# A change to a kernel

A Trainium2 kernel in raw Bass. Each change is traced through the code before it is run; then its result is given, and at the end why.

## The inputs

The reference program's inputs, by name, type and shape:

~~~text
x: float32 [3125, 64]
src: int32 [100000]
dst: int32 [100000]
edge_attr_32: float32 [100000, 32]
L1_gnn_We: float32 [32, 64]
L1_gnn_be: float32 [64]
L1_gnn_W1: float32 [64, 64]
L1_gnn_b1: float32 [64]
L1_gnn_gamma: float32 [64]
L1_gnn_beta: float32 [64]
L1_gnn_W2: float32 [64, 64]
L1_gnn_b2: float32 [64]
L2_gnn_W: float32 [64, 64]
L2_gnn_b: float32 [64]
L2_gnn_Wr: float32 [64, 64]
L2_gnn_br: float32 [64]
L3_gnn_W: float32 [64, 256]
L3_gnn_att_src: float32 [1, 4, 64]
L3_gnn_att_dst: float32 [1, 4, 64]
L3_gnn_bias: float32 [64]
~~~

## The kernel

This version passes the check below. Parts that the changes do not touch are left out, as marked.

~~~python
from contextlib import ExitStack
import concourse.bass as bass
from concourse import mybir
ALU = mybir.AluOpType
ACT = mybir.ActivationFunctionType
AX = mybir.AxisListType.X
F32 = mybir.dt.float32
F16 = mybir.dt.float16
BF16 = mybir.dt.bfloat16
I32 = mybir.dt.int32
P = 128
LO = 2048.0
class Count:
    def __init__(self, eng, sem):
        self.eng, self.sem, self.n, self.base = eng, sem, 0, 0
    def add(self, ins):
        ins.then_inc(self.sem, 1)
        self.n += 1
        return ins
    def here(self):
        self.eng.wait_ge(self.sem, self.base + self.n)
    def loop(self, i, per):
        self.base, self.n0, self.per = i * per, self.n, per
    def end(self, times):
        assert self.n - self.n0 == self.per, (self.n - self.n0, self.per)
        self.base, self.n = 0, self.n0 + self.per * times
def gnn_kernel(nc, x, dst, edges, We, be, W1, b1, gamma, beta, W2, b2, Wl, bl, Wr, br, Wg, att_s, att_d, bias_g, out):
    N, D = x.shape
    E = dst.shape[0]
    DE = edges.shape[1] - 2
    T = -(-N // P)
    W = 13
    K = 4
    WG = 11
    G = 22
    SLOT = P * K
    NW = W * WG * G
    ROW = 160
    R = E // ROW
    NC = WG * K
    KEY = T * W
    EC = DE + 2
    H = att_s.shape[1]
    TP = T * P
    BL = [(t, min(4, T - t)) for t in range(0, T, 4)]
    NB = len(BL)
    HOPS = 10
    EPS = 1e-5
    LAST = N - (T - 1) * P
    XS = 256.0
    S1 = D + 1
    RB = 6
    NG = 5
    NT = T // NG
    BANKS = ((0, 3, 2, 4, 5), (1, 0, 3, 2, 4), (5, 1, 0, 3, 2), (4, 5, 1, 0, 2), (3, 4, 5, 1, 2))
    EARLY = 15
    SEED = float(0x5F3759DF)
    RING = 3
    SLOTS = 2
    PART = ((0, 0, 6), (1, 2, 6), (1, 6, 13), (2, 5, 13), (3, 9, 13))
    NODES = ((0, 6), (2, 13), (5, 13), (9, 13))
    WIDE = [(T * (b_ - a_) + 1) // 2 * 2 for a_, b_ in NODES]
    OK = [sum(WIDE[:k]) for k in range(K + 1)]
    UNITS = ((0, 3), (3, 6), (6, 9), (9, WG))
    U = 3
    NU = len(UNITS)
    GE = 125
    GC = E // GE
    BIG = 3e38
    GS = H * D + H
    WIDEST = 16.0
    STEEP = 2.0 ** 40
    MOST = 2048.0
    with ExitStack() as ctx:
        def sb(name, shape, dt):
            return ctx.enter_context(nc.sbuf_tensor(name, shape, dt))
        def ps(name, shape, dt=F32):
            return ctx.enter_context(nc.psum_tensor(name, shape, dt))
        def sem(name):
            return ctx.enter_context(nc.semaphore(name))
        starts_d = nc.dram_tensor("starts_d", (256,), I32)
        C = sb("C", [P, T, TP], F16)
# ... lines 83 to 109 left out
        with ExitStack() as built:
            def bb(name, shape, dt):
                return built.enter_context(nc.sbuf_tensor(name, shape, dt))
            iota_p = bb("iota_p", [P, P], F16)
            iota_key = bb("iota_key", [P, OK[K]], F16)
            iota_j = bb("iota_j", [P, W, 2], F16)
            iota_t = bb("iota_t", [P, T, 2], F16)
            woff = bb("woff", [P, WG, K], F32)
            with ExitStack() as search:
                def tb(name, shape, dt):
                    return search.enter_context(nc.sbuf_tensor(name, shape, dt))
# ... lines 121 to 126 left out
                st_i = tb("st_i", [P, 2], I32)
            raw = bb("raw", [P, 2, WG, K, EC], I32)
            ohp = bb("ohp", [P, SLOTS * U, K, P], F16)
            ohk = bb("ohk", [P, SLOTS * U, OK[K]], F16)
            ohj = bb("ohj", [P, 2, W, NC], F16)
            oht = bb("oht", [P, 2, T, NC], F16)
            eahl = bb("eahl", [P, NC, 2 * DE + 1], F16)
            ki = bb("ki", [P, 2, WG, K], I32)
            key2 = bb("key2", [P, 2, WG, K, 2], F16)
            pl2 = bb("pl2", [P, 2, WG, K, 2], F16)
            dl16 = bb("dl16", [P, WG, K], F16)
            kt1 = bb("kt1", [P, WG, K], F16)
            tv16 = bb("tv16", [P, WG, K], F16)
        xs = sb("xs", [P, T, D], F32)
        with ExitStack() as layers:
            def lb(name, shape, dt):
                return layers.enter_context(nc.sbuf_tensor(name, shape, dt))
            GH = lb("GH", [P, 2, T, 2 * D], F16)
            plo = lb("plo", [P, 2, 4, D], F32)
            S = lb("S", [P, 2, 4, D], F32)
            V = lb("V", [P, 2, 4, D], F32)
# ... lines 148 to 152 left out
        F = sb("F", [P, T, 4 * S1], F16)
        FN = sb("FN", [P, T, 2 * S1], F16)
# ... lines 155 to 183 left out
        def gb(n, dt):
            a = place[0]
            place[0] += n * (1 if dt == F16 else 2)
            place[0] += place[0] % 2
            v_ = Cs[:, a:a + n * (1 if dt == F16 else 2)]
            return v_ if dt == F16 else v_.bitcast(dt)
# ... lines 190 to 217 left out
        gh_d = nc.dram_tensor("gh_d", (TP, 2 * D), F16).ap()
        ts_d = nc.dram_tensor("ts_d", (TP, GS), F32).ap()
        td_d = nc.dram_tensor("td_d", (TP, 2 * H), F32).ap()
# ... lines 221 to 234 left out
        s_rows = sem("s_rows")
        s_start = sem("s_start")
        s_startd = sem("s_startd")
        s_startrow = sem("s_startrow")
        s_raw = [sem(f"s_raw{i}") for i in range(2)]
        s_ki = sem("s_ki")
        s_kt = sem("s_kt")
        s_pl = sem("s_pl")
        s_ohj = sem("s_ohj")
        s_oht = sem("s_oht")
        s_oh = sem("s_oh")
        s_deg = sem("s_deg")
        s_ohused = sem("s_ohused")
        s_evict = sem("s_evict")
        s_chk = sem("s_chk")
        s_chks = sem("s_chks")
        s_wsq = sem("s_wsq")
        s_flag = sem("s_flag")
        s_wsqs = sem("s_wsqs")
# ... lines 254 to 260 left out
        AGO = WG
        HALVES = ((0, 6), (6, WG))
        def back(w):
            return RING if w >= RING else max(k for k in range(WG) if k % RING == w) * -1 + WG + w
        def attrs(par, w0, w1_):
            return raw[:, par].bitcast(F32).rearrange("p w k c -> p (w k) c")[:, w0 * K:w1_ * K, 2:]
        def by_act(h, b, t):
            return t % 10 != 8 if h == H - 1 or b in (0, NG - 1) else t % 5 != 3
        def steps(h, b, t):
            return sum(by_act(h_, b_, t_) for h_ in range(H) for b_ in range(NG) for t_ in range(T) if (h_, b_, t_) <= (h, b, t))
        def pairs_of(t0):
            return F[:, t0:t0 + NT, :].rearrange("p t (e l c) -> p (t e) l c", e=2, l=2)
        def unit(h, b, t):
            return (h * NG + b) * T + t
        TURN = {}
# ... lines 276 to 279 left out
        def before(h, b, j):
            mine = TURN[h, b, j]
            same = [n_ for (h_, b_, j_), n_ in TURN.items() if BANKS[b_][j_] == BANKS[b][j] and n_ < mine]
            return max(same) + 1 if same else 0
        def gathered(kk, i=None):
            return (g_gath[2 + (kk - 8) // 4], (kk - 8) % 4) if i is None else (g_gath[kk], i)
# ... lines 286 to 372 left out
        s_degacc = sem("s_degacc")
        s_hi = sem("s_hi")
        s_dif = sem("s_dif")
        s_lo = sem("s_lo")
        s_v = sem("s_v")
        s_g = sem("s_g")
# ... lines 379 to 381 left out
        def _(sp):
# ... lines 383 to 387 left out
            sp.wait_ge(s_startrow, 16)
            def load_half(g, par, half):
                w0, w1_ = HALVES[half]
                _, begins = nc.values_load_multi_w_load_instructions(
                    starts_row[0:1, bass.ds(g * WG + w0, w1_ - w0)], engines=[mybir.EngineType.SP], min_val=0, max_val=E,
                    skip_runtime_bounds_check_because="the starts are counts, and were held to E on the chip, and SLOT edges to no node follow the last one")
                for w, s in enumerate(begins):
                    sp.dma_start(raw[:, par, w0 + w], edges[bass.ds(s, SLOT), :].rearrange("(k p) c -> p k c", p=P)).then_inc(s_raw[par], 16)
            for g in range(2):
                for half in range(2):
                    load_half(g, g, half)
            with sp.Fori(0, G // 2 - 1) as i:
                for par in range(2):
                    g = i * 2 + (2 + par)
                    for half in range(2):
                        sp.wait_ge(s_lo, i * (2 * NU) + (par * NU + 2 * half + 2))
                        load_half(g, par, half)
            sp.wait_ge(s_degacc, 1)
            sp.wait_ge(s_eaev, G)
            sp.wait_ge(s_xpad, 1)
            sp.dma_start(xs[:, 0:T - 1, :], x[0:(T - 1) * P, :].rearrange("(t p) d -> p t d", p=P)).then_inc(s_x, 16)
            sp.dma_start(xs[0:LAST, T - 1, :], x[(T - 1) * P:N, :]).then_inc(s_x, 16)
            for e, a_ in enumerate((att_s, att_d)):
                sp.dma_start(att[:, e], a_.to_broadcast([P, H, D])).then_inc(s_x, 16)
            sp.wait_ge(s_flag, 1)
            dense = sp.value_load(flag[0:1, 0:1], min_val=0, max_val=1)
            def chunks(scan):
                with sp.Fori(0, GC) as ch:
                    sp.wait_ge(g_done, scan * GC + (ch + 1))
                    sp.dma_start(g_raw[0:GE, :], edges[bass.ds(ch * GE, GE), :]).then_inc(g_load, 16)
# ... lines 418 to 420 left out
            def general_hop(kk, par):
                with sp.If(dense == 0):
                    sp.wait_ge(s_gh, kk * NB + NB)
                    sp.dma_start(gh_d.rearrange("(t p) c -> p t c", p=P), GH[:, par]).then_inc(g_tab, 16)
                    sp.wait_ge(g_tab, kk * 16 + 16)
                    sp.sem_inc(g_pad, 1)
                    chunks(kk + 1)
# ... lines 428 to 458 left out
        def _(pool):
# ... lines 460 to 472 left out
            for k in range(K):
                pool.iota(iota_key[:, OK[k]:OK[k + 1]], pattern=[[1, WIDE[k]]], base=T * NODES[k][0], channel_multiplier=0, allow_small_or_imprecise_dtypes=True).then_inc(s_iota, 1)
            pool.iota(iota_j[:], pattern=[[1, W], [0, 2]], base=0, channel_multiplier=0, allow_small_or_imprecise_dtypes=True).then_inc(s_iota, 1)
            pool.iota(iota_t[:], pattern=[[1, T], [0, 2]], base=1, channel_multiplier=0, allow_small_or_imprecise_dtypes=True).then_inc(s_iota, 1)
            pool.iota(woff[:], pattern=[[W, WG], [0, K]], base=0, channel_multiplier=0, allow_small_or_imprecise_dtypes=True).then_inc(s_iota, 1)
            pool.wait_ge(s_rowidx, 1)
            for b in range(2):
                pool.indirect_dma_start(out=rows_i[:, b, :], out_offset=None, in_=dst.rearrange("(r c) -> r c", c=ROW),
                                        in_offset=bass.IndirectOffsetOnAxis(ap=row_i[:, b:b + 1], axis=0)).then_inc(s_rows, 16)
            pool.memset(C[:, :, NW:TP], 0.0).then_inc(s_iota, 1)
            pool.memset(eaT[0:S1, NW:TP], 0.0).then_inc(s_iota, 1)
            pool.memset(eahl[:, :, 2 * DE:2 * DE + 1], 1.0).then_inc(s_iota, 1)
            pool.wait_ge(s_iota, 12)
            pool.wait_ge(s_degacc, 1)
            pool.wait_ge(s_eaev, G)
            pool.memset(xs[:, T - 1, :], 0.0).then_inc(s_xpad, 1)
            pool.wait_ge(s_x, 64)
            def side(kk, b):
                t0, n = BL[b]
                m = kk * NB + b
                pool.wait_ge(s_xcu, m + (1 + (b == 0)))
                pool.tensor_tensor(xc[:, b % 2, 0:n, :], xs[:, t0:t0 + n, :], nrm[:, 3, t0:t0 + n, None].to_broadcast([P, n, D]), ALU.mult).then_inc(s_xc, 1)
            pool.wait_ge(s_flag, 1)
            dense = pool.value_load(flag[0:1, 0:1], min_val=0, max_val=1)
            def general_consts(done):
                pool.iota(g_iota, pattern=[[1, TP]], base=0, channel_multiplier=0, allow_small_or_imprecise_dtypes=True).then_inc(done, 1)
                pool.iota(g_jid, pattern=[[P, T]], base=0, channel_multiplier=1, allow_small_or_imprecise_dtypes=True).then_inc(done, 1)
                pool.memset(g_zero, 0.0).then_inc(done, 1)
                pool.memset(g_one, 1.0).then_inc(done, 1)
                pool.memset(g_ea, 1.0).then_inc(done, 1)
# ... lines 503 to 505 left out
            def general_hop(kk, which):
                with pool.If(dense == 0):
                    pool.wait_ge(g_tab, kk * 16 + 16)
                    pool.sem_inc(g_pad, 1)
                    with pool.Fori(0, GC) as ch:
                        pool.wait_ge(g_load, (kk + 1) * (16 * GC) + (ch * 16 + 16))
                        pool.sem_inc(g_pad, 1)
                        pool.indirect_dma_start(out=g_rows[0:GE, :], out_offset=None, in_=gh_d,
                                                in_offset=bass.IndirectOffsetOnAxis(ap=g_raw[0:GE, 0:1], axis=0)).then_inc(which[0], 16)
# ... lines 515 to 542 left out
            pool.wait_ge(s_am, 1)
            pool.partition_all_reduce(amax[:, 1, :], amax[:, 0, :], P, bass.bass_isa.ReduceOp.max).then_inc(s_A, 1)
            pool.wait_ge(s_flag3, 1)
            dense3 = pool.value_load(flag[0:1, 1:2], min_val=0, max_val=1)
# ... lines 547 to 565 left out
        def _(act):
# ... lines 567 to 575 left out
            WL = 16 * 16
            act.wait_ge(s_iota, 12)
            def positions(i, k):
                par = k % 2
                act.wait_ge(s_kt, i * 2 + (k + 1))
                act.activation(kt1[:], ki[:, 0], ACT.Identity, bias=onesP[:]).then_inc(s_pl, 1)
                act.wait_ge(s_ki, i * 2 + (k + 1))
                act.activation(pl2[:, par], ki[:, 1, :, :, None].to_broadcast([P, WG, K, 2]), ACT.Copy).then_inc(s_pl, 1)
            def high_attrs(i, k, u):
                w0, w1_ = UNITS[u]
                act.wait_ge(s_raw[k % 2], i * (16 * WG) + 16 * WG * (k // 2 + 1))
                act.activation(eahl[:, w0 * K:w1_ * K, 0:DE], attrs(k % 2, w0, w1_), ACT.Copy).then_inc(s_hi, 1)
            def low_attrs(i, k, u):
                w0, w1_ = UNITS[u]
                act.wait_ge(s_dif, i * (2 * NU) + (k * NU + u + 1))
                act.activation(eahl[:, w0 * K:w1_ * K, DE:2 * DE], attrs(k % 2, w0, w1_), ACT.Copy, scale=LO).then_inc(s_lo, 1)
            def evict(i, par, w):
                wi = i * (2 * WG) + (par * WG + w)
                act.wait_ge(s_ohused, wi + (AGO + 1))
                act.activation(C[:, :, bass.ds(wi * W, W)], pk[w % RING][:, 0:KEY].rearrange("p (j t) -> p t j", t=T), ACT.Copy).then_inc(s_evict, 1)
            def build_group(i, par, more):
                for w in range(WG):
                    evict(i, par, w)
                    if w in (0, 3):
                        low_attrs(i, par, 2 + w // 3)
                    if more and w in (6, 9):
                        low_attrs(i, par + 1, w // 3 - 2)
                    if more and w + 1 in [u_[1] for u_ in UNITS]:
                        high_attrs(i, par + 1, [u_[1] for u_ in UNITS].index(w + 1))
                    if more and w == 4:
                        positions(i, par + 1)
                act.activation(eaT[0:S1, bass.ds((i * 2 + par) * (WG * W), WG * W)], pea[par][0:65, 0:WG * W], ACT.Copy).then_inc(s_eaev, 1)
            positions(0, 0)
            for u in range(NU):
                high_attrs(0, 0, u)
            for u in range(2):
                low_attrs(0, 0, u)
            with act.Fori(0, G // 2 - 1) as i:
                for par in range(2):
                    build_group(i, par, True)
            build_group(G // 2 - 1, 0, True)
            build_group(G // 2 - 1, 1, False)
            def low(kk, b, extra=0):
                t0, n = BL[b]
                act.wait_ge(s_agg, kk * NB + (b + 1))
                if isinstance(kk, int) and kk >= 10:
                    if b >= 2 and kk != 11:
                        act.wait_ge(s_o, (kk - 10) // 2 * NB + b - 1)
                    elif kk == 11 and b < 2:
                        act.wait_ge(s_o, NB)
                    else:
                        act.wait_ge(s_free, kk * NB + NB + b - 1 + (b == 0))
                else:
                    act.wait_ge(s_free, kk * NB + (NB + b - 1 + (b == 0)))
                act.activation(plo[:, b % 2, 0:n, :], bank[:, b, 0:n * 2 * D].rearrange("p (t c) -> p t c", c=2 * D)[:, :, D:2 * D], ACT.Copy, scale=1.0 / LO).then_inc(s_plo, 1)
            def root(m, n):
                act.wait_ge(s_var, m + 1)
                act.activation(sd[:, 0:n], mv[:, 0:n, 1], ACT.Sqrt, bias=eps_c[:]).then_inc(s_sd, 1)
            act.wait_ge(s_dmax, 1)
            act.activation(nrm[:, 0:2, :], nrm[:, 2:4, :], ACT.Sqrt).then_inc(s_dsq, 1)
# ... lines 636 to 644 left out
            def l1_take(b):
                t0, n = BL[b]
                act.wait_ge(s_m7, b + 1)
                act.activation(zT[0:D, b % 2, 0:n * P], bank[0:D, 7, 0:n * P], ACT.Copy).then_inc(s_oT, 1)
            def l1_take2(b):
                t0, n = BL[b]
                act.wait_ge(s_h, b + 1)
                act.activation(eaT[0:D, t0 * P:(t0 + n) * P], bank[0:D, b, 0:n * P], ACT.Identity, bias=vecs[:, 0:1]).then_inc(s_hT, 1)
            for b in range(NB + 2):
                if b < NB:
# ... lines 655 to 659 left out
            act.wait_ge(s_bnv, 1)
            act.activation(bnv[:, 2:3], bnv[:, 1:2], ACT.Sqrt, bias=eps_c[0:D, :]).then_inc(s_bnsd, 1)
            act.wait_ge(s_bn, 1)
            for b, (t0, n) in enumerate(BL):
                act.activation(eaT[0:D, t0 * P:(t0 + n) * P], eaT[0:D, t0 * P:(t0 + n) * P], ACT.Relu, bias=bnv[:, 5:6], scale=bnv[:, 4:5]).then_inc(s_relu, 1)
                if b >= 1:
                    root(NB + b - 1, BL[b - 1][1])
# ... lines 667 to 669 left out
            def l2_take(b):
                n = BL[b][1]
                act.wait_ge(s_m7, NB + b + 1)
                act.activation(zT[:, b % 2, 0:n * P], bank[:, 7, 0:n * P], ACT.Copy).then_inc(s_oT, 1)
            def high_x(b):
                t0, n = BL[b]
                act.wait_ge(s_x3, b + 1)
                act.activation(V[:, b % 2, 0:n, :], xs[:, t0:t0 + n, :], ACT.Copy, scale=LO).then_inc(s_xh, 1)
                act.activation(GH[:, 1, t0:t0 + n, 0:D], xs[:, t0:t0 + n, :], ACT.Copy).then_inc(s_xh, 1)
            def turned(b):
                t0, n = BL[b]
                act.wait_ge(s_xt, b + 1)
                act.activation(xT[:, t0 * P:(t0 + n) * P], bank[:, b, 0:n * P], ACT.Copy).then_inc(s_xT, 1)
# ... lines 683 to 694 left out
            act.wait_ge(s_arg, 1)
            act.activation(ex[:], ex[:], ACT.Exp, scale=1.0 / XS).then_inc(s_exp, 1)
            act.wait_ge(s_flag3, 1)
            dense3 = act.value_load(flag[0:1, 1:2], min_val=0, max_val=1)
            with act.If(dense3 == 1):
                act.activation(small[0:1, 62:63], onesP[0:1, :], ACT.Sigmoid)
                act.wait_ge(s_den, 2)
                def high_f(h, g):
                    gi = h * NG + g
                    t0 = g * NT
                    act.wait_ge(s_vx, gi + 1)
                    if h:
                        act.wait_ge(s_Mu, unit(h - 1, NG - 1, t0 + NT - 1) + 1)
                    act.activation(pairs_of(t0)[:, :, 0, 0:D], Vx.rearrange("p t e d -> p (t e) d"), ACT.Copy, scale=1.0 / LO).then_inc(s_fhi, 1)
                    act.activation(F[:, t0:t0 + NT, :].rearrange("p t (a c) -> p t a c", c=S1)[:, :, :, D],
                                   den[:, :, :, h, t0:t0 + NT].rearrange("p e l t -> p t (e l)"), ACT.Copy).then_inc(s_fhi, 1)
                def take(h, b):
                    act.wait_ge(s_Mu, unit(h, b, T - 1) + 1)
                    act.wait_ge(s_post, h * NG + b)
                    for j in range(NT):
                        t = b * NT + j
                        act.activation(r1[:, j], bank[:, BANKS[b][j], 0:2 * S1], ACT.Identity, scale=ex[:, 1, h, t:t + 1]).then_inc(s_c2, 1)
                def copy_nad(blk):
                    act.wait_ge(s_nad, blk + 1)
                    act.activation(nadS, pnad, ACT.Copy).then_inc(s_nads, 1)
                    act.wait_ge(s_nads, blk + 1)
                for h in range(H):
                    for b in range(NG):
# ... lines 723 to 726 left out
                        for t in range(T):
# ... lines 728 to 736 left out
                            if by_act(h, b, t):
                                if mi >= RB:
                                    act.wait_ge(s_Mu, mi - RB + 1)
                                act.activation(Mr[:, mi % RB, :], nadS, ACT.Sigmoid, bias=steep[:, h, t:t + 1], scale=-STEEP / XS).then_inc(s_step, 1)
                take(H - 1, NG - 1)
                act.activation(small[0:1, 63:64], onesP[0:1, :], ACT.Sqrt)
# ... lines 743 to 753 left out
        def _(v):
# ... lines 755 to 763 left out
            for b in range(2):
                c.add(v.tensor_scalar(fs[:], fb[:], wlo[:, b:b + 1], None, ALU.is_lt, ALU.add, accum_out=cnt[:, b:b + 1]))
                c.here()
            c.add(v.tensor_scalar(cnt[:, 2:4], cnt[:, 0:2], -1.0, 0.0, ALU.add, ALU.max))
            c.here()
            v.tensor_copy(row_i[:], cnt[:, 2:4]).then_inc(s_rowidx, 1)
# ... lines 770 to 776 left out
            c.here()
            c.add(v.tensor_scalar(cnt[:, 0:2], cnt[:, 6:8], float(E), None, ALU.min))
            c.here()
            v.tensor_copy(st_i[:], cnt[:, 0:2]).then_inc(s_start, 1)
            def pairs(ap, n):
                return ap.rearrange("p (n e) -> p n e", e=2)[:, None, :, :].to_broadcast([P, n, ap.shape[1] // 2, 2])
            def along(one_hots, ramp, values):
                n = ramp.shape[1]
                v_ = values.rearrange("p w k -> p (w k)").rearrange("p (m e) -> p m e", e=2)[:, None, :, :].to_broadcast([P, n, NC // 2, 2])
                return v.tensor_tensor(one_hots.rearrange("p n (m e) -> p n m e", e=2), ramp[:, :, None, :].to_broadcast([P, n, NC // 2, 2]), v_, ALU.is_equal)
            def keys(i, k, step):
                par = k % 2
                edge = raw[:, par]
                c.here()
                if step == 0:
                    v.wait_ge(s_raw[par], i * (16 * WG) + 16 * WG * (k // 2 + 1))
                    if k:
                        v.wait_ge(s_pl, i * 4 + 2 * k)
                    v.tensor_scalar(ki[:, 0], edge[:, :, :, 0], 7, None, ALU.arith_shift_right).then_inc(s_kt, 1)
                    c.add(v.tensor_tensor(dl16[:], edge[:, :, :, 1], woff[:], ALU.subtract))
                    v.tensor_scalar(ki[:, 1], edge[:, :, :, 0], 127, None, ALU.bitwise_and).then_inc(s_ki, 1)
                elif step == 1:
                    v.wait_ge(s_kt, i * 2 + (k + 1))
                    c.add(v.scalar_tensor_tensor(key2[:, par], dl16[:, :, :, None].to_broadcast([P, WG, K, 2]), float(T), ki[:, 0, :, :, None].to_broadcast([P, WG, K, 2]), ALU.mult, ALU.add))
                    c.add(v.tensor_scalar(woff[:], woff[:], float(W * WG), None, ALU.add))
                    if k:
                        v.wait_ge(s_ohused, i * (2 * WG) + (k - 1) * WG + AGO)
                    along(ohj[:, par], iota_j[:], dl16[:]).then_inc(s_ohj, 1)
                    v.wait_ge(s_pl, i * 4 + (2 * k + 1))
                    c.add(v.scalar_tensor_tensor(tv16[:], dl16[:], W - 0.5, kt1[:], ALU.is_lt, ALU.mult))
                else:
                    along(oht[:, par], iota_t[:], tv16[:]).then_inc(s_oht, 1)
            def rest(i, k, u):
                w0, w1_ = UNITS[u]
                v.wait_ge(s_hi, i * (2 * NU) + (k * NU + u + 1))
                v.tensor_tensor(attrs(k % 2, w0, w1_), attrs(k % 2, w0, w1_), eahl[:, w0 * K:w1_ * K, 0:DE], ALU.subtract).then_inc(s_dif, 1)
            def build_unit(i, par, u):
                w0, w1_ = UNITS[u]
                n = w1_ - w0
                o = u % SLOTS * U
                v.wait_ge(s_ohused, i * (2 * WG) + (par * WG + AGO + (UNITS[u - SLOTS][1] if u >= SLOTS else UNITS[u + SLOTS][1] - WG)))
                for k in range(K):
                    half = WIDE[k] // 2
                    v.tensor_tensor(ohk[:, o:o + n, OK[k]:OK[k + 1]].rearrange("p w (n e) -> p w n e", e=2), pairs(iota_key[:, OK[k]:OK[k + 1]], n),
                                    key2[:, par, w0:w1_, k, None, :].to_broadcast([P, n, half, 2]), ALU.is_equal)
                v.tensor_tensor(ohp[:, o:o + n].rearrange("p w k (n e) -> p (w k) n e", e=2), pairs(iota_p[:], n * K),
                                pl2[:, par, w0:w1_].rearrange("p w k e -> p (w k) e")[:, :, None, :].to_broadcast([P, n * K, P // 2, 2]), ALU.is_equal).then_inc(s_oh, 1)
            def build_group(i, par, more):
                v.wait_ge(s_pl, i * 4 + (2 * par + 2))
                for u in range(NU):
                    build_unit(i, par, u)
                    if u < 2:
                        rest(i, par, u + 2)
                    elif more:
                        rest(i, par + 1, u - 2)
                    if more and u:
                        keys(i, par + 1, u - 1)
            for step in range(3):
                keys(0, 0, step)
            c.here()
            for u in range(2):
                rest(0, 0, u)
            with v.Fori(0, G // 2 - 1) as i:
                c.loop(i, 2 * 4)
                for par in range(2):
                    build_group(i, par, True)
                c.end(G // 2 - 1)
            build_group(G // 2 - 1, 0, True)
            build_group(G // 2 - 1, 1, False)
            v.wait_ge(s_deg, 1)
            v.tensor_copy(dego[:], pdeg[:, 0:T]).then_inc(s_degacc, 1)
            v.sem_inc(s_free, NB)
            WL = 16 * 16
# ... lines 850 to 853 left out
            c.add(v.tensor_reduce(chk[:, 0:1], bank[:, 7, 0:T], AX, ALU.add))
            c.add(v.tensor_scalar(nrm[:, 3, :], bank[:, 7, 0:T], 1.0, None, ALU.max))
            c.add(v.tensor_copy(wlrT[:], bank[:, 7, P:P + D]))
            c.here()
            c.add(v.tensor_scalar(nrm[:, 2, :], dego[:], 1.0, None, ALU.max))
            c.here()
            c.add(v.tensor_scalar(small[:, 0:T], nrm[:, 3, :], MOST, None, ALU.is_gt))
# ... lines 861 to 875 left out
            def ends(done, n_):
                for e in range(2):
                    last = v.tensor_copy(g_sd[0:GE, e:e + 1], g_raw[0:GE, e:e + 1])
                    last.then_inc(done, 1)
            with v.If(dense == 0):
# ... lines 881 to 899 left out
                v.wait_ge(g_close, 2)
                v.tensor_scalar(nrm[:, 3, :], bank[:, 7, 0:T], 1.0, None, ALU.max).then_inc(g_taken, 1)
                v.tensor_scalar(nrm[:, 2, :], dego[:], 1.0, None, ALU.max).then_inc(g_taken, 1)
                v.wait_ge(g_taken, NB + 3)
            v.sem_inc(s_dmax, 1)
            def general_hop(kk):
                with v.If(dense == 0):
                    with v.Fori(0, GC) as ch:
                        v.wait_ge(g_load, (kk + 1) * (16 * GC) + (ch * 16 + 16))
                        v.wait_ge(g_done, (kk + 1) * GC + (ch + 1))
                        v.tensor_copy(g_sd[0:GE, 1:2], g_raw[0:GE, 1:2]).then_inc(g_vH, 1)
                        v.wait_ge(g_vH, kk * GC + (ch + 1))
                        v.tensor_scalar(g_ohd[0:GE, :], g_iota[0:GE, :], g_sd[0:GE, 1:2], None, ALU.is_equal).then_inc(g_oh, 1)
# ... lines 913 to 925 left out
            def cols(row, t0, n):
                return nrm[:, row, t0:t0 + n, None].to_broadcast([P, n, D])
            def split(src, par, t0, n):
                c.here()
                c.add(v.tensor_scalar(GH[:, par, t0:t0 + n, 0:D], src, 1.0 / LO, None, ALU.mult))
                c.here()
                v.scalar_tensor_tensor(GH[:, par, t0:t0 + n, D:2 * D], GH[:, par, t0:t0 + n, 0:D], -LO, src, ALU.mult, ALU.add).then_inc(s_gh, 1)
# ... lines 933 to 938 left out
            def high(b, n):
                return bank[:, b, 0:n * 2 * D].rearrange("p (t c) -> p t c", c=2 * D)[:, :, 0:D]
            def sums(kk, b, frees):
                t0, n = BL[b]
                v.wait_ge(s_plo, kk * NB + (b + 1))
                c.here()
                ins = v.tensor_tensor(S[:, b % 2, 0:n, :], high(b, n), plo[:, b % 2, 0:n, :], ALU.add)
                if frees:
                    ins.then_inc(s_free, 1)
                    v.wait_ge(s_free, kk * NB + (NB + b + 1))
                else:
                    c.add(ins)
                    c.here()
                return S[:, b % 2, 0:n, :]
            def l0_block(kk, b, par):
                t0, n = BL[b]
                s_ = sums(kk, b, True)
                c.add(v.tensor_tensor(s_, s_, cols(2, t0, n), ALU.mult))
                c.here()
                v.wait_ge(s_xc, kk * NB + (b + 1))
                v.wait_ge(s_gh, kk * NB + (NB + b - 1 + (b == 0)))
                v.tensor_tensor(V[:, b % 2, 0:n, :], s_, xc[:, b % 2, 0:n, :], ALU.add).then_inc(s_xcu, 1)
                v.wait_ge(s_xcu, kk * NB + (b + 3))
                split(V[:, b % 2, 0:n, :], par, t0, n)
# ... lines 963 to 1074 left out
            def low_x(b):
                t0, n = BL[b]
                v.wait_ge(s_xh, 2 * b + 2)
                v.scalar_tensor_tensor(GH[:, 1, t0:t0 + n, D:2 * D], GH[:, 1, t0:t0 + n, 0:D], -LO, V[:, b % 2, 0:n, :], ALU.mult, ALU.add).then_inc(s_xl, 1)
# ... lines 1079 to 1142 left out
                def scaled(h, g):
                    gi = h * NG + g
                    t0 = g * NT
                    v.wait_ge(s_xw, gi + 1)
                    if gi:
                        v.wait_ge(s_F, gi)
                    v.tensor_tensor(Vx, pxw.rearrange("p (t d) -> p t d", d=D)[:, :, None, :].to_broadcast([P, NT, 2, D]),
                                    E2[:, :, h, t0:t0 + NT].rearrange("p e t -> p t e")[:, :, :, None].to_broadcast([P, NT, 2, D]), ALU.mult).then_inc(s_vx, 1)
                def low_f(h, g):
                    gi = h * NG + g
                    t0 = g * NT
                    v.wait_ge(s_fhi, 2 * gi + 2)
                    c.add(v.scalar_tensor_tensor(pairs_of(t0)[:, :, 1, 0:D], pairs_of(t0)[:, :, 0, 0:D], -LO, Vx.rearrange("p t e d -> p (t e) d"), ALU.mult, ALU.add))
                    c.here()
                    v.tensor_scalar(FN[:, t0:t0 + NT, :], F[:, t0:t0 + NT, 2 * S1:4 * S1], -1.0, None, ALU.mult).then_inc(s_F, 1)
                def evicted(h, b):
                    for j in range(NT):
                        t = b * NT + j
                        v.wait_ge(s_c2, TURN[h, b, j] + 1)
                        v.scalar_tensor_tensor(r1[:, j], bank[:, BANKS[b][j], 2 * S1:4 * S1], ex[:, 3, h, t:t + 1], r1[:, j], ALU.mult, ALU.add).then_inc(s_ring, 1)
                def post(h, b):
                    t0 = b * NT
                    v.wait_ge(s_ring, TURN[h, b, NT - 1] + 1)
                    c.add(v.scalar_tensor_tensor(q, r1[:, :, S1:2 * S1], 1.0 / LO, r1[:, :, 0:S1], ALU.mult, ALU.add))
                    c.here()
                    c.add(v.tensor_scalar(rd[:], q[:, :, D], 1e-16 * XS, float(H), ALU.add, ALU.mult))
                    c.here()
                    c.add(v.reciprocal(rd[:], rd[:]))
                    c.here()
                    c.add(v.tensor_tensor(q[:, :, 0:D], q[:, :, 0:D], rd[:, :, None].to_broadcast([P, NT, D]), ALU.mult))
                    c.here()
                    v.tensor_tensor(acc[:, t0:t0 + NT, :], acc[:, t0:t0 + NT, :], q[:, :, 0:D], ALU.add).then_inc(s_post, 1)
# ... lines 1175 to 1248 left out
            with v.Else():
# ... lines 1250 to 1263 left out
                with v.Fori(0, GC) as ch:
# ... lines 1265 to 1271 left out
                    with v.Fori(0, T) as t:
# ... lines 1273 to 1276 left out
                        v.wait_ge(g_vM, ch * (4 * T) + (t * 4 + 3))
                        v.tensor_reduce(g_mx, g_val, AX, ALU.max).then_inc(g_vM, 1)
                        v.wait_ge(g_vM, ch * (4 * T) + (t * 4 + 4))
                        v.tensor_tensor(g_nm[:, bass.ds(t, 1), :], g_nm[:, bass.ds(t, 1), :], g_mx[:, None, :], ALU.max).then_inc(g_vM, 1)
                    v.wait_ge(g_vM, ch * (4 * T) + (4 * T + 1))
                    v.sem_inc(g_mxd, 1)
# ... lines 1283 to 1297 left out
                with v.Fori(0, H) as h:
                    with v.Fori(0, GC) as ch:
# ... lines 1300 to 1306 left out
                        v.wait_ge(g_vT, k_ + 3)
                        v.scalar_tensor_tensor(g_w[0:GE, H:2 * H], g_w[0:GE, 0:H], 0.2, g_w[0:GE, 0:H], ALU.mult, ALU.max).then_inc(g_vT, 1)
                        v.wait_ge(g_vT, k_ + 4)
                        v.tensor_tensor(g_w[0:GE, 2 * H:3 * H], g_w[0:GE, H:2 * H], g_rd[0:GE, 0:H], ALU.subtract).then_inc(g_wa, 1)
# ... lines 1311 to 1318 left out
                    for q_ in range(4):
                        a_, z_ = 7 * q_, min(7 * q_ + 7, T)
                        v.tensor_copy(g_num[:, a_:z_, :], bank[:, q_, 0:(z_ - a_) * S1].rearrange("p (t c) -> p t c", c=S1)).then_inc(g_acc, 1)
                    w_ = g_ws[:, 2, :, bass.ds(h, 1)]
# ... lines 1323 to 1339 left out
        def _(pe):
# ... lines 1341 to 1348 left out
            with pe.Fori(0, G // 2) as i:
                for par in range(2):
                    g = i * 2 + par
                    pe.wait_ge(s_ohj, g + 1)
                    pe.wait_ge(s_oht, g + 1)
                    for w in range(WG):
                        wi = g * WG + w
                        r = w % RING
                        o = w % (SLOTS * U)
                        if w in [u_[0] for u_ in UNITS]:
                            u = [u_[0] for u_ in UNITS].index(w)
                            pe.wait_ge(s_lo, g * NU + (u + 1))
                            pe.wait_ge(s_oh, g * NU + (u + 1))
                        pe.wait_ge(s_evict, wi + (1 + AGO - back(w)))
                        if w == 0:
                            pe.matmul(pea[par][0:65, 0:3 * (TP - NW)].rearrange("p (a j) -> p a j", a=3), ident16[:, 0:65], C[:, 0:3, NW:TP], start=True, stop=False)
                        for q_, (k, j0, j1) in enumerate(PART):
                            a_ = OK[k] + T * (j0 - NODES[k][0])
                            pe.matmul(pk[r][:, T * j0:T * j1], ohp[:, o, k], ohk[:, o, a_:a_ + T * (j1 - j0)], start=q_ == 0, stop=q_ == len(PART) - 1)
                        for k, (j0, j1) in enumerate(NODES):
                            ch = w * K + k
                            pe.matmul(pdeg[:, 0:T], ohp[:, o, k], oht[:, par, :, ch], start=False, stop=False)
                            last = pe.matmul(pea[par][0:65, w * W + j0:w * W + j1], eahl[:, ch, :], ohj[:, par, j0:j1, ch], start=False, stop=w == WG - 1 and k == K - 1)
                        last.then_inc(s_ohused, 1)
            pe.matmul(pdeg[:, 0:T], ident16[:], C[:, 0, NW:NW + T], start=False, stop=True).then_inc(s_deg, 1)
            WL = 16 * 16
# ... lines 1375 to 1385 left out
            def zeros(banks, cols_, start, sem_=None):
                for b_ in banks:
                    last = pe.matmul(bank[:, b_, 0:cols_], g_zero[0:1, 0:P], g_zero[0:1, 0:cols_], start=start, stop=not start)
                    if sem_ is not None:
                        last.then_inc(sem_, 1)
                return last
# ... lines 1392 to 1445 left out
            def squares(b):
                if b == 3:
                    pe.wait_ge(s_wsq, 1)
                    pe.matmul(bank[0:1, 7, 0:GS + H], onesP[0:D, :], wsq[0:D, :], start=True, stop=True).then_inc(s_wsqs, 1)
# ... lines 1450 to 1454 left out
            def l1_sum(b):
                t0, n = BL[b]
                pe.wait_ge(s_o, b + 1)
                if b >= 1:
                    pe.wait_ge(s_oT, b)
                pe.matmul(bank[0:D, 7, 0:n * P], weS[:], eaT[0:S1, t0 * P:(t0 + n) * P], start=True, stop=False)
                for j in range(n):
                    last = pe.matmul(bank[0:D, 7, j * P:(j + 1) * P], z[:, b % 2, j, 0:D], ident[:], start=False, stop=j == n - 1)
                last.then_inc(s_m7, 1)
            def l1_up(b):
                t0, n = BL[b]
                pe.wait_ge(s_oT, b + 1)
                pe.matmul(bank[0:D, b, 0:n * P], w1[:], zT[0:D, b % 2, 0:n * P], start=True, stop=True).then_inc(s_h, 1)
            def after1(b):
                if b >= 1:
                    l1_sum(b - 1)
                if b >= 2:
                    l1_up(b - 2)
# ... lines 1473 to 1483 left out
            def l2_turn(b):
                n = BL[b][1]
                pe.wait_ge(s_o, NB + b + 1)
                pe.wait_ge(s_xc, 9 * NB + b + 1)
                pe.wait_ge(s_oT, NB + b)
                for j in range(n):
                    last = pe.matmul(bank[:, 7, j * P:(j + 1) * P], z[:, b % 2, j, :], ident[:], start=j == 0, stop=j == n - 1)
                last.then_inc(s_m7, 1)
            def l2_down(b):
                n = BL[b][1]
                pe.wait_ge(s_oT, NB + b + 1)
                for j in range(n):
                    last = pe.matmul(bank[:, b, j * D:(j + 1) * D], zT[:, b % 2, j * P:(j + 1) * P], wlrT[:], start=j == 0, stop=j == n - 1)
                last.then_inc(s_y, 1)
            def l3_turn(b):
                t0, n = BL[b]
                pe.wait_ge(s_xl, b + 1)
                for j in range(n):
                    last = pe.matmul(bank[:, b, j * P:(j + 1) * P], GH[:, 1, t0 + j, :], ident16[:], start=j == 0, stop=j == n - 1)
                last.then_inc(s_xt, 1)
            def after2(b):
                if b >= 1:
                    l2_turn(b - 1)
                if b >= 2:
                    l2_down(b - 2)
                if b >= 4:
                    l3_turn(b - 4)
# ... lines 1511 to 1528 left out
                def xw(h, g, blk):
                    gi = h * NG + g
                    if gi:
                        pe.wait_ge(s_vx, gi)
                    pe.wait_ge(s_nads, blk + 1)
                    for j in range(NT):
                        for e in range(2):
                            last = pe.matmul(pxw[:, j * D:(j + 1) * D], xT[:, (g * NT + j) * P:(g * NT + j + 1) * P], whl[:, e, h * D:(h + 1) * D], start=j == 0 and e == 0, stop=j == NT - 1 and e == 1)
                    last.then_inc(s_xw, 1)
                def nad(h, b):
                    for a_, z_ in ((0, 4 * P), (4 * P, NG * P)):
                        for e in range(2):
                            last = pe.matmul(pnad[:, a_:z_], nad_w[:, h, e, :], xT[:, b * NT * P + a_:b * NT * P + z_], start=e == 0, stop=e == 1)
                    last.then_inc(s_nad, 1)
                def plain(k, t_, t, start):
                    pe.matmul(bank[:, k, 2 * S1:4 * S1], C[:, t, t_ * P:(t_ + 1) * P], FN[:, t, :], start=start, stop=False)
                def masked(k, mi, j, t, a_, z_, start):
                    return pe.matmul(bank[:, k, a_:z_], Mr[:, mi % RB, j * P:(j + 1) * P], F[:, t, a_:z_], start=start, stop=t == T - 1)
# ... lines 1547 to 1625 left out
_INS = ["L1_gnn_We", "L1_gnn_be", "L1_gnn_W1", "L1_gnn_b1", "L1_gnn_gamma", "L1_gnn_beta", "L1_gnn_W2", "L1_gnn_b2",
        "L2_gnn_W", "L2_gnn_b", "L2_gnn_Wr", "L2_gnn_br", "L3_gnn_W", "L3_gnn_att_src", "L3_gnn_att_dst", "L3_gnn_bias"]
_OUTS = [((3125, 64), "float32")]
def kernel(**inputs):
# ... lines 1630 to 1638 left out
    after = _np.zeros((512, packed["edges"].shape[1]), packed["edges"].dtype)
# ... lines 1640 to 1642 left out
    for name, a in packed.items():
        arrays[f"in_{name}_dram"] = a
        args.append(nc.dram_tensor(f"in_{name}_dram", a.shape, _mybir.dt.from_np(a.dtype), kind="ExternalInput").ap())
    for i, (shape, dtype) in enumerate(_OUTS):
        dt = _mybir.dt.from_np(_np.dtype(dtype))
        args.append(nc.dram_tensor(f"out_{i}_dram", shape, dt, kind="ExternalOutput").ap())
# ... lines 1649 to 1653 left out
~~~

## The check

Each version is built for the chip and then run in the instruction-level simulator with its race detector on. The run must end, and the outputs must be finite and agree with the reference within bounds. A version can fail by a data race, a semaphore race, a deadlock, NaN or inf, wrong values, a read of memory that it has not written, or a refusal by the build. The simulator fills memory that was never written with NaN and refuses most reads of bytes that still belong to an earlier tile. The race detector takes semaphore waits and drains, with what follows from them, as order. Queue order serves between TensorE's matmuls and transposes, except in the row-tile case below; on another engine it does not order a compute instruction's write after an earlier compute instruction's read, whatever the distance. It also counts as data races, when nothing orders them, two engines on one PSUM bank and 32-partition quadrant, reads included; two matmuls from different row tiles of one tiling mode into one bank and quadrant; and two Pool instructions in which different Q7 cores both read or both write the same 16 partitions, the cores being counted from each operand's start partition. A wait on an engine's compute instruction covers its earlier compute instructions. Most reads of SBUF or PSUM bytes last written under another tensor's name are refused, padding included.

## Change 1, to the kernel above

~~~diff
--- before.py
+++ after.py
@@ -1,3 +1,4 @@
+import math
 from contextlib import ExitStack
 import concourse.bass as bass
 from concourse import mybir
@@ -64,6 +65,10 @@
     UNITS = ((0, 3), (3, 6), (6, 9), (9, WG))
     U = 3
     NU = len(UNITS)
+    BELL = (0, 2)
+    STRETCH = 8.0
+    ONE = (math.log(2.0 / math.sqrt(math.pi))) ** 0.5 - 1.7e-4
+    FAR = 1000.0
     GE = 125
     GC = E // GE
     BIG = 3e38
@@ -133,6 +138,9 @@
             eahl = bb("eahl", [P, NC, 2 * DE + 1], F16)
             ki = bb("ki", [P, 2, WG, K], I32)
             key2 = bb("key2", [P, 2, WG, K, 2], F16)
+            key1 = bb("key1", [P, 2, WG], F16)
+            bell = bb("bell", [P, 2, WG], F32)
+            peak = bb("peak", [P, 1], F32)
             pl2 = bb("pl2", [P, 2, WG, K, 2], F16)
             dl16 = bb("dl16", [P, WG, K], F16)
             kt1 = bb("kt1", [P, WG, K], F16)
@@ -241,6 +249,10 @@
         s_kt = sem("s_kt")
         s_pl = sem("s_pl")
         s_ohj = sem("s_ohj")
+        s_bias = sem("s_bias")
+        s_key1 = sem("s_key1")
+        s_bell = sem("s_bell")
+        s_peak = sem("s_peak")
         s_oht = sem("s_oht")
         s_oh = sem("s_oh")
         s_deg = sem("s_deg")
@@ -400,7 +412,7 @@
                 for par in range(2):
                     g = i * 2 + (2 + par)
                     for half in range(2):
-                        sp.wait_ge(s_lo, i * (2 * NU) + (par * NU + 2 * half + 2))
+                        sp.wait_ge(s_lo, i * 4 + (par * 2 + half + 1))
                         load_half(g, par, half)
             sp.wait_ge(s_degacc, 1)
             sp.wait_ge(s_eaev, G)
@@ -482,6 +494,7 @@
             pool.memset(C[:, :, NW:TP], 0.0).then_inc(s_iota, 1)
             pool.memset(eaT[0:S1, NW:TP], 0.0).then_inc(s_iota, 1)
             pool.memset(eahl[:, :, 2 * DE:2 * DE + 1], 1.0).then_inc(s_iota, 1)
+            pool.memset(peak[:], ONE).then_inc(s_peak, 1)
             pool.wait_ge(s_iota, 12)
             pool.wait_ge(s_degacc, 1)
             pool.wait_ge(s_eaev, G)
@@ -582,34 +595,48 @@
                 act.wait_ge(s_ki, i * 2 + (k + 1))
                 act.activation(pl2[:, par], ki[:, 1, :, :, None].to_broadcast([P, WG, K, 2]), ACT.Copy).then_inc(s_pl, 1)
             def high_attrs(i, k, u):
-                w0, w1_ = UNITS[u]
+                w0, w1_ = HALVES[u]
                 act.wait_ge(s_raw[k % 2], i * (16 * WG) + 16 * WG * (k // 2 + 1))
                 act.activation(eahl[:, w0 * K:w1_ * K, 0:DE], attrs(k % 2, w0, w1_), ACT.Copy).then_inc(s_hi, 1)
             def low_attrs(i, k, u):
-                w0, w1_ = UNITS[u]
-                act.wait_ge(s_dif, i * (2 * NU) + (k * NU + u + 1))
+                w0, w1_ = HALVES[u]
+                act.wait_ge(s_dif, i * 4 + (k * 2 + u + 1))
                 act.activation(eahl[:, w0 * K:w1_ * K, DE:2 * DE], attrs(k % 2, w0, w1_), ACT.Copy, scale=LO).then_inc(s_lo, 1)
             def evict(i, par, w):
                 wi = i * (2 * WG) + (par * WG + w)
                 act.wait_ge(s_ohused, wi + (AGO + 1))
                 act.activation(C[:, :, bass.ds(wi * W, W)], pk[w % RING][:, 0:KEY].rearrange("p (j t) -> p t j", t=T), ACT.Copy).then_inc(s_evict, 1)
+            def bells(i, k, u):
+                w0, w1_ = UNITS[u]
+                if u == 0:
+                    act.wait_ge(s_key1, i * 2 + (k + 1))
+                    act.activation(bell[:, k % 2], key1[:, k % 2], ACT.Identity, bias=peak[:], scale=STRETCH).then_inc(s_bias, 1)
+                    act.wait_ge(s_bias, i * 2 + (k + 1))
+                for w in range(w0, w1_):
+                    last = act.activation(ohk[:, w % (SLOTS * U), OK[1]:OK[2]], iota_key[:, OK[1]:OK[2]], ACT.Square, bias=bell[:, k % 2, w:w + 1], scale=-STRETCH)
+                last.then_inc(s_bell, 1)
             def build_group(i, par, more):
                 for w in range(WG):
                     evict(i, par, w)
-                    if w in (0, 3):
-                        low_attrs(i, par, 2 + w // 3)
-                    if more and w in (6, 9):
-                        low_attrs(i, par + 1, w // 3 - 2)
-                    if more and w + 1 in [u_[1] for u_ in UNITS]:
-                        high_attrs(i, par + 1, [u_[1] for u_ in UNITS].index(w + 1))
+                    if w == 2:
+                        bells(i, par, 2)
+                    if more and w == 8:
+                        bells(i, par + 1, 0)
+                    if w == 0:
+                        low_attrs(i, par, 1)
+                    if more and w == 9:
+                        low_attrs(i, par + 1, 0)
+                    if more and w in (5, 10):
+                        high_attrs(i, par + 1, w // 10)
                     if more and w == 4:
                         positions(i, par + 1)
                 act.activation(eaT[0:S1, bass.ds((i * 2 + par) * (WG * W), WG * W)], pea[par][0:65, 0:WG * W], ACT.Copy).then_inc(s_eaev, 1)
+            act.wait_ge(s_peak, 1)
             positions(0, 0)
-            for u in range(NU):
+            for u in range(2):
                 high_attrs(0, 0, u)
-            for u in range(2):
-                low_attrs(0, 0, u)
+            low_attrs(0, 0, 0)
+            bells(0, 0, 0)
             with act.Fori(0, G // 2 - 1) as i:
                 for par in range(2):
                     build_group(i, par, True)
@@ -799,6 +826,10 @@
                     v.wait_ge(s_kt, i * 2 + (k + 1))
                     c.add(v.scalar_tensor_tensor(key2[:, par], dl16[:, :, :, None].to_broadcast([P, WG, K, 2]), float(T), ki[:, 0, :, :, None].to_broadcast([P, WG, K, 2]), ALU.mult, ALU.add))
                     c.add(v.tensor_scalar(woff[:], woff[:], float(W * WG), None, ALU.add))
+                    c.here()
+                    if k >= 2:
+                        v.wait_ge(s_bias, i * 2 + (k - 1))
+                    v.tensor_scalar(key1[:, par], key2[:, par, :, 1, 0], FAR, -FAR, ALU.min, ALU.max).then_inc(s_key1, 1)
                     if k:
                         v.wait_ge(s_ohused, i * (2 * WG) + (k - 1) * WG + AGO)
                     along(ohj[:, par], iota_j[:], dl16[:]).then_inc(s_ohj, 1)
@@ -807,8 +838,8 @@
                 else:
                     along(oht[:, par], iota_t[:], tv16[:]).then_inc(s_oht, 1)
             def rest(i, k, u):
-                w0, w1_ = UNITS[u]
-                v.wait_ge(s_hi, i * (2 * NU) + (k * NU + u + 1))
+                w0, w1_ = HALVES[u]
+                v.wait_ge(s_hi, i * 4 + (k * 2 + u + 1))
                 v.tensor_tensor(attrs(k % 2, w0, w1_), attrs(k % 2, w0, w1_), eahl[:, w0 * K:w1_ * K, 0:DE], ALU.subtract).then_inc(s_dif, 1)
             def build_unit(i, par, u):
                 w0, w1_ = UNITS[u]
@@ -816,6 +847,8 @@
                 o = u % SLOTS * U
                 v.wait_ge(s_ohused, i * (2 * WG) + (par * WG + AGO + (UNITS[u - SLOTS][1] if u >= SLOTS else UNITS[u + SLOTS][1] - WG)))
                 for k in range(K):
+                    if k == 1 and u in BELL:
+                        continue
                     half = WIDE[k] // 2
                     v.tensor_tensor(ohk[:, o:o + n, OK[k]:OK[k + 1]].rearrange("p w (n e) -> p w n e", e=2), pairs(iota_key[:, OK[k]:OK[k + 1]], n),
                                     key2[:, par, w0:w1_, k, None, :].to_broadcast([P, n, half, 2]), ALU.is_equal)
@@ -825,17 +858,16 @@
                 v.wait_ge(s_pl, i * 4 + (2 * par + 2))
                 for u in range(NU):
                     build_unit(i, par, u)
-                    if u < 2:
-                        rest(i, par, u + 2)
-                    elif more:
-                        rest(i, par + 1, u - 2)
+                    if u == 0:
+                        rest(i, par, 1)
+                    elif more and u == 3:
+                        rest(i, par + 1, 0)
                     if more and u:
                         keys(i, par + 1, u - 1)
             for step in range(3):
                 keys(0, 0, step)
             c.here()
-            for u in range(2):
-                rest(0, 0, u)
+            rest(0, 0, 0)
             with v.Fori(0, G // 2 - 1) as i:
                 c.loop(i, 2 * 4)
                 for par in range(2):
@@ -1357,8 +1389,10 @@
                         o = w % (SLOTS * U)
                         if w in [u_[0] for u_ in UNITS]:
                             u = [u_[0] for u_ in UNITS].index(w)
-                            pe.wait_ge(s_lo, g * NU + (u + 1))
+                            pe.wait_ge(s_lo, g * 2 + (1 + (u >= 2)))
                             pe.wait_ge(s_oh, g * NU + (u + 1))
+                            if u in BELL:
+                                pe.wait_ge(s_bell, g * len(BELL) + (BELL.index(u) + 1))
                         pe.wait_ge(s_evict, wi + (1 + AGO - back(w)))
                         if w == 0:
                             pe.matmul(pea[par][0:65, 0:3 * (TP - NW)].rearrange("p (a j) -> p a j", a=3), ident16[:, 0:65], C[:, 0:3, NW:TP], start=True, stop=False)
~~~

### Trace

1. The diff, hunk by hunk.
- `import math`; constants `BELL = (0, 2)`, `STRETCH = 8.0`, `ONE`, `FAR = 1000.0`.
- Buffers `key1` [P,2,WG] F16, `bell` [P,2,WG] F32, `peak` [P,1] F32; semaphores `s_bias`, `s_key1`, `s_bell`, `s_peak`.
- SP: the `s_lo` threshold before `load_half` is counted in halves.
- Pool: memset of `peak`.
- ACT: `high_attrs`/`low_attrs` go by `HALVES`; new `bells` writes the `OK[1]:OK[2]` part of `ohk`; `build_group` is rescheduled, with a new prologue.
- DVE: `keys` step 1 writes `key1`; `rest` goes by halves; `build_unit` skips k == 1 for units 0 and 2.
- PE: new `s_lo` thresholds and `s_bell` waits.

2. SP reload of `raw`. The threshold is `i * 4 + (par * 2 + half + 1)`. For i=0, par=0, half=0 it is 1, the first `low_attrs(0,0,0)`; for i=9, par=1, half=1 it is 40, the second half of group 19, whose buffer group 21 takes. Could DVE still be reading columns 0 and 1? `low_attrs` waits for `s_dif`, and `rest(g,0)` sits at u == 3, after `keys(g)` step 0 at u == 1. A wait on `s_dif` covers those reads, and the window ranges equal the loaded ones. It closes.

3. `s_hi`, `s_dif`, `s_lo` counts: two per group each. Highs come at w == 5 (`w // 10` = 0) and w == 10 (1), rests at u == 3 of the previous group and u == 0, lows at w == 9 of the previous group and w == 0. For group 1: `s_hi` 3 and 4, `s_dif` 3 and 4, `s_lo` 3 and 4, all in order. PE waits for `g * 2 + (1 + (u >= 2))`: units 0 and 1 cover windows 0 to 5 (half 0), units 2 and 3 cover 6 to 10. The count is right.

4. Can `high_attrs` overwrite `eahl` that PE still reads? Half 0 of the next group is written after `evict(…,5)`, which waited for `wi + (AGO + 1)`, hence window 5 finished. Half 1 comes after window 10. The low parts come later still. Before the next high write, ACT has waited for `s_dif`, which covers the subtract's read. No race.

5. `ohk` slots from ACT. Unit 0 uses slots 0, 1, 2, last read by windows 6 to 8 of the previous group; `bells(i, par + 1, 0)` follows evict 8. Unit 2 uses the same slots after windows 0 to 2, and `bells(i, par, 2)` follows evict 2. DVE writes k == 1 only at units 1 and 3, slots 3 to 5. PE waits for `g * len(BELL) + (BELL.index(u) + 1)`: group 0 gives 1 and 2, group 21 gives 43 and 44, which matches the increments.

6. `key1` and `bell` reuse. `key1` has an explicit wait only for k >= 2. For k == 1, i = 1 (group 3), the earlier reader is the Identity of group 1. DVE reaches step 1 in group 2 after `build_unit` u=0 waited for `s_ohused` 22 + 9 = 31, so window 8 of group 1 is done, and PE had waited for both bells of group 1. That orders it. For k == 2, `s_bias` 2i+1 covers group 2i. The Identity that rewrites `bell` for group g waits for `s_key1`, behind DVE's wait for window 8 of group g-2, behind the last Square of that group. These close by chain.

7. RAW within the engines. `c.here()` precedes the `key1` op, so `key2` is complete; `s_bias` is waited for before the Squares; `s_peak` is waited for before any use of `peak`. The new DVE op is not in `c`, so `c.loop(i, 2 * 4)` still counts 1 + 3 per group. Both `[P,1]` biases are F32 in SBUF, legal for ACT.

8. Deadlock? At w == 8 ACT waits for `key1` of group g+1, made at DVE u == 2. Before that DVE needs window 2, `s_ohused` for earlier units and `s_kt`; the `s_pl` wait after it comes from w == 4. Low at w == 9 needs `rest` at u == 3, which needs window 5 and the high of w == 5. None depends on a later ACT instruction. No cycle.

9. Values of `bells`. What must `ohk` hold? DVE's version is `ALU.is_equal`, so 1 at the key and 0 elsewhere. The new line is `ACT.Square, bias=bell[...], scale=-STRETCH`, with `bell` = 8·key + `ONE`. The Trainium skill's ScalarE page gives `out = func(scale * in + bias)`. The result is (8·(key − iota) + `ONE`)².
`ONE` = sqrt(ln(2/sqrt(π))) − 0.00017 = sqrt(0.12078) − 0.00017 = 0.3474. At a match the square gives 0.1207, not 1. One key away it gives 8.3474² = 69.7 or 7.6526² = 58.6, not 0. The constant suits a bell 2/sqrt(π)·exp(−x²), which is 1 at that x and vanishes at 8, but the printed function is Square.

10. How large do the values become in F16? N = 3125 gives T = 25; `NODES[1]` is (2, 13), so the ramp runs from 50 to 324. A key anywhere in the ramp's middle is more than 32 from one end; already at distance 33 the square is about (264)² = 69,700, above F16's 65,504. With a key clamped at 1000 it reaches (8·950)² ≈ 5.8e7. So the F16 write overflows in every window of units 0 and 2, starting with group 0, window 0.

11. Where does it go? `pe.matmul(pk[r]..., ohp[:, o, k], ohk[...])` for the two k == 1 parts multiplies these infs by the zeros of `ohp`: 0·inf is NaN, summed over all 128 edges. That fills most of `pk` for nodes 2 to 12, and `evict` copies it into `C`. Could the later check on `chk` turn to the general path and rescue the output? Part of that is left out, but the infs and NaNs have already been produced in `ohk`, PSUM and `C`. If F16 conversion saturated instead, the result would be finite and grossly wrong.

12. Space: `key1` 44 B, `bell` 88 B and `peak` 4 B per partition; growth is small and the total cannot be formed.

13. Forecast: synchronisation appears sound in all chains followed. The function applied is certain to yield non-one-hot values on every schedule, and the overflow to inf, then NaN in the matmul, comes first. Merely wrong finite values are the lesser possibility.

Verdict before the run: it produces NaN or inf (chance of passing: 4 in 100).

### Result

The version produced NaN or inf.

~~~text
NonfiniteError: ohk has 8056 nonfinite elements, 62.9375%
~~~

## Trying a fix

Steps 9 to 11 found it: Square in bells overflows F16. The message's 12800 elements (8056 are 62.9375%) match the first k == 1 matmul's 128 by 100 slice of ohk. A repair that keeps Square must keep the squares within the range of the dtype they are written in and turn them into exact 1 and 0.

~~~diff
--- before.py
+++ after.py
@@ -67,7 +67,8 @@
     NU = len(UNITS)
     BELL = (0, 2)
-    STRETCH = 8.0
-    ONE = (math.log(2.0 / math.sqrt(math.pi))) ** 0.5 - 1.7e-4
-    FAR = 1000.0
+    STRETCH = 0.25
+    ONE = 0.0
+    STEEPER = 32.0
+    FAR = 400.0
     GE = 125
     GC = E // GE
@@ -253,4 +254,5 @@
         s_key1 = sem("s_key1")
         s_bell = sem("s_bell")
+        s_dist = sem("s_dist")
         s_peak = sem("s_peak")
         s_oht = sem("s_oht")
@@ -615,5 +617,8 @@
                 for w in range(w0, w1_):
                     last = act.activation(ohk[:, w % (SLOTS * U), OK[1]:OK[2]], iota_key[:, OK[1]:OK[2]], ACT.Square, bias=bell[:, k % 2, w:w + 1], scale=-STRETCH)
-                last.then_inc(s_bell, 1)
+                last.then_inc(s_dist, 1)
+                act.wait_ge(s_dist, i * 4 + (k * 2 + BELL.index(u) + 1))
+                o = w0 % (SLOTS * U)
+                act.activation(ohk[:, o:o + w1_ - w0, OK[1]:OK[2]], ohk[:, o:o + w1_ - w0, OK[1]:OK[2]], ACT.Relu, bias=onesP[:], scale=-STEEPER).then_inc(s_bell, 1)
             def build_group(i, par, more):
                 for w in range(WG):
~~~

Keys clamped to 400 lie at most 725 from the ramp, so the square stays below 33,000 in F16. A match gives 0 and Relu(1) = 1; distance one gives 0.0625 and Relu(-1) = 0. Two s_dist increments per group match the new waits, and s_bell keeps its count behind the Relu. No buffer grows. Remaining risks are one more semaphore and faults in left-out lines or in the rescheduling that the NaN hid. Chance of passing: 85 in 100.

The patched version passed the check.

The run confirms that the patch cures the fault and that the rescheduled counts hold in the simulator; it was not run on a chip. `bells` stays on ACT. Given up are the single activation per window and the old constants: each unit now adds one Relu over `ohk` behind a wait on `s_dist`, which that in-place read needs. `import math` is left unused. No other printed place needs the same mending.

## Why change 1 failed

The rule comes from the code and from the ScalarE page's `out = func(scale * in + bias)`: the activation, or the chain of activations, that replaces a comparison that builds a one-hot must end with 1 at the key and 0 elsewhere, and each value written on the way must fit its tensor's dtype at the farthest operand. Before the change `ALU.is_equal` wrote 1 or 0 whatever the distance, so keys far outside the ramp did no harm. On a chip 0.121 and 58.6 in place of 1 and 0 would spoil `C` too (not run).

The trace in hindsight. The forecast was right. Step 9 decided it by evaluating the printed function at the key and one away; step 10 added the F16 limit. One false number, in step 10: "the ramp runs from 50 to 324". `WIDE[1]` is (275 + 1) // 2 · 2 = 276, so it runs to 325; the two k == 1 parts read 50 to 324.

The first result settles step 11's doubt about saturation: the simulator's F16 write gives nonfinite elements. It does not show the NaN in `pk` or `C`. The patched version keeps the waits of steps 2 to 8, with one more inside `bells`, and passed with the race detector on, which supports those steps. The rescue question in step 11 rested on left-out lines and was not needed.

To carry over. When a comparison that builds a one-hot is replaced by one or more activations, evaluate the printed functions at a match, one step away and at the farthest operand, and hold each value written there against the range of its dtype.
